# A change to a kernel

A Trainium2 kernel in Tile for eight cores. Each change is traced through the code before it is run; then its result is given, and at the end why.

## The inputs

From the reference program:

~~~python
kernel_name = 'mk_xattn_ffn_d1_seqx_r4_f8169c'
~~~

The reference program's inputs, by name, type and shape, before any split over the cores:

~~~text
x: bfloat16 [8, 256, 256]
ctx_1024: bfloat16 [8, 120, 256]
L0_ffn_w1_w: bfloat16 [1024, 256]
L0_ffn_w1_s: bfloat16 [1024]
L0_ffn_w2_w: bfloat16 [1024, 256]
L0_ffn_w2_s: bfloat16 [1024]
L0_ffn_h1_w: bfloat16 [1024, 1024]
L0_ffn_h1_s: bfloat16 [1024]
L0_ffn_h2_w: bfloat16 [1024, 1024]
L0_ffn_h2_s: bfloat16 [1024]
L0_ffn_w3_w: bfloat16 [256, 1024]
L0_ffn_w3_s: bfloat16 [256]
~~~

## The kernel

This version passes the check below.

~~~python
import concourse.bass as bass
import concourse.tile as tile
from concourse import mybir
from concourse.libnrt import (
    PhysicalAddress,
    get_dma_mask_from_physical,
    logical_to_physical_core_id,
)
ACT = mybir.ActivationFunctionType
ALU = mybir.AluOpType
BF16 = mybir.dt.bfloat16
F32 = mybir.dt.float32
F32R = mybir.dt.float32r
T = 256
H = 256
S = 120
F = 1024
EPS = 1e-5
def input_shard_spec():
    return {
        "x": (("core_a", "core_b", "hbm"), None, None),
        "ctx_1024": (("core_a", "core_b", "hbm"), None, None),
    }
def kernel(tc, ins, outs):
    nc = tc.nc
    out = outs[0][:].flatten_outer_dims()
    x = ins["x"][:].flatten_outer_dims()
    ctx = ins["ctx_1024"][:].flatten_outer_dims()
    w1, w2 = ins["L0_ffn_w1_w"][:], ins["L0_ffn_w2_w"][:]
    h1, h2, w3 = ins["L0_ffn_h1_w"][:], ins["L0_ffn_h2_w"][:], ins["L0_ffn_w3_w"][:]
    scales = [ins[f"L0_ffn_{n}_s"][:] for n in ("w1", "w2", "h1", "h2")]
    s3 = ins["L0_ffn_w3_s"][:]
    ET = mybir.EngineType
    with (
        tc.sbuf_pool(name="c", bufs=1) as cp,
        tc.sbuf_pool(name="wk", bufs=3) as wk,
        tc.psum_pool(name="ps", bufs=6) as pp,
        tc.psum_pool(name="py", bufs=1) as py,
        tc.manual_schedule(engines={ET.PE, ET.Activation, ET.DVE, ET.SP, ET.Pool}),
    ):
        xT = cp.tile([128, 2, T], BF16, name="xT")
        w2T = cp.tile([128, 2, F], BF16, name="w2T")
        W1P, H1P, H2P = (1024,), (384, 256, 384), (512, 512)
        w1T = [cp.tile([128, 2, n], BF16, name=f"w1T{i}") for i, n in enumerate(W1P)]
        h1T = [cp.tile([128, 8, n], BF16, name=f"h1T{i}") for i, n in enumerate(H1P)]
        h2T = [cp.tile([128, 8, n], BF16, name=f"h2T{i}") for i, n in enumerate(H2P)]
        w3T = cp.tile([128, 8, 256], BF16, name="w3T")
        x_sb = [cp.tile([128, H], BF16, name=f"x{j}") for j in range(2)]
        c_sb = cp.tile([S, H], BF16, name="c_sb")
        sc_n = cp.tile([128, 128], BF16, name="sc_n")
        s3b = cp.tile([128, H], BF16, name="s3b")
        def load_T(wT, w, i):
            lo = sum(t.shape[-1] for t in wT[:i])
            nc.sync.dma_start_transpose(out=wT[i][:], in_=w[lo : lo + wT[i].shape[-1], :])
        def out_blocks(wT):
            return [
                t[:, :, c : c + 128] for t in wT for c in range(0, t.shape[-1], 128)
            ]
        nc.sync.dma_start(out=c_sb[:], in_=ctx)
        nc.gpsimd.dma_start(out=x_sb[1][:], in_=x[128:256, :])
        nc.sync.dma_start(out=x_sb[0][:], in_=x[0:128, :])
        nc.sync.dma_start_transpose(out=w2T[:], in_=w2)
        for wT, w in ((w1T, w1), (h1T, h1), (h2T, h2)):
            for i in range(len(wT)):
                load_T(wT, w, i)
        nc.sync.dma_start_transpose(out=w3T[:], in_=w3)
        pid = nc.sync.partition_id()
        def load_scales():
            for q in range(4):
                nc.gpsimd.dma_start(
                    out=sc_n[q * 8 : (q + 1) * 8, :],
                    in_=scales[q].rearrange("(t p) -> t p", p=128),
                )
        ident = cp.tile([128, 128], BF16, name="ident")
        wz = cp.tile([128, 256], BF16, name="wz")
        nc.vector.memset(wz[:], 0.0)
        nc.vector.memset(ident[:], 1.0)
        nc.vector.memset(sc_n[:], 0.0)
        nc.gpsimd.affine_select(
            out=ident[:], in_=ident[:], compare_op=ALU.is_equal, fill=0.0,
            base=0, pattern=[[-1, 128]], channel_multiplier=1,
        )
        load_scales()
        identf = cp.tile([128, 128], F32, name="identf")
        nhalf = cp.tile([128, 1], F32, name="nhalf")
        nc.vector.memset(nhalf[:], -0.5)
        def norm_tiles(n):
            st = [cp.tile([128, 9], F32, name=f"st{n}{j}") for j in range(2)]
            for j in range(2):
                nc.vector.memset(st[j][:, 6:8], 0.0)
                nc.vector.memset(st[j][:, 8:9], H * EPS)
            mv = [cp.tile([128, 2], F32, name=f"mv{n}{j}") for j in range(2)]
            rs = [cp.tile([128, 1], F32, name=f"rs{n}{j}") for j in range(2)]
            return st, mv, rs
        def rstd(mv, rs):
            nc.gpsimd.tensor_tensor(out=rs[:], in0=mv[:, 1:2], in1=nhalf[:], op=ALU.pow)
        st1, mv1, rstd1 = norm_tiles(1)
        st2, mv2, rstd2 = norm_tiles(2)
        c_off = cp.tile([128, 128], BF16, name="c_off")
        nc.vector.memset(c_off[:], -1.0 / H)
        c_diag = cp.tile([128, 128], BF16, name="c_diag")
        nc.vector.tensor_scalar(
            out=c_diag[:], in0=ident[:], scalar1=-1.0 / H, scalar2=None, op0=ALU.add
        )
        nc.vector.tensor_copy(out=identf[:], in_=ident[:])
        tiny = cp.tile([128, 4], F32, name="tiny")
        def preload(func, i):
            nc.scalar.activation(out=tiny[:, i : i + 1], in_=wz[:, 0:1], func=func)
        def bank(name, dt=F32):
            return pp.tile([128, 512 if dt == F32 else 1024], dt, name=name, tag="mm")
        yq = [py.tile([128, 512], F32, name=f"yq{j}") for j in range(2)]
        y = [yq[j][:, :H] for j in range(2)]
        rb = [yq[1 - j][:, 256:384] for j in range(2)]
        def warm(ps, n, cols=256):
            for _ in range(n):
                nc.tensor.matmul(
                    ps[:, :cols], lhsT=wz[:, :128], rhs=wz[:, :cols], start=True, stop=True
                )
        preload(ACT.Gelu_apprx_tanh, 0)
        wps = bank("wps")
        warm(wps, 10)
        cjunk = cp.tile([S, H], BF16, name="cjunk")
        cmean = cp.tile([S, 1], F32, name="cmean")
        nc.vector.tensor_scalar(
            out=cjunk[:], in0=c_sb[:], scalar1=1.0 / H, scalar2=0.0, op0=ALU.mult, op1=ALU.add,
            accum_out=cmean[:],
        )
        cc = cp.tile([S, H], BF16, name="cc")
        nc.vector.tensor_scalar(
            out=cc[:], in0=c_sb[:], scalar1=cmean[:, 0:1], scalar2=None, op0=ALU.subtract
        )
        nc.vector.bn_stats(out=st1[0][:, 0:6], in_=x_sb[0][:])
        nc.vector.bn_aggr(out=mv1[0][:], in_=st1[0][:])
        rstd(mv1[0], rstd1[0])
        nc.vector.bn_stats(out=st1[1][:, 0:6], in_=x_sb[1][:])
        nc.vector.bn_aggr(out=mv1[1][:], in_=st1[1][:])
        rstd(mv1[1], rstd1[1])
        cT_ps = bank("cT_ps", BF16)
        z = [bank(f"z{j}") for j in range(2)]
        xT_ps = [z[j][:].bitcast(BF16)[:, :256] for j in range(2)]
        cT = cp.tile([128, 2, S], BF16, name="cT")
        A, B = slice(0, 128), slice(128, 256)
        half = (A, B)
        def x_T(j):
            for k in range(2):
                nc.tensor.transpose(xT_ps[j][:, half[k]], x_sb[j][:, half[k]], ident[:])
            if j == 1:
                nc.scalar.copy(
                    out=xT[:, :, half[j]], in_=xT_ps[j].rearrange("p (k t) -> p k t", k=2)
                )
        x_T(0)
        nc.scalar.copy(
            out=xT[:, :, A], in_=xT_ps[0].rearrange("p (k t) -> p k t", k=2)
        )
        for k in range(2):
            nc.tensor.transpose(cT_ps[:, k * 128 : k * 128 + S], cc[:, half[k]], ident[:S, :S])
        for k in range(2):
            nc.scalar.copy(out=cT[:, k, :], in_=cT_ps[:, k * 128 : k * 128 + S])
        x_T(1)
        def plain_x(j):
            nc.tensor.matmul(
                y[j], lhsT=ident[:], rhs=x_sb[j][:], start=True, stop=False,
                skip_group_check=True,
            )
        plain_x(0)
        yc = [bank(f"yc{j}") for j in range(2)]
        def centred_x(j, ks=(0, 1)):
            for k in ks:
                for q in range(2):
                    nc.tensor.matmul(
                        yc[j][:, half[k]], lhsT=(c_diag if q == 0 else c_off)[:],
                        rhs=xT[:, k if q == 0 else 1 - k, half[j]],
                        start=(k == 0 and q == 0), stop=False, skip_group_check=True,
                    )
        for j in range(2):
            for k in range(2):
                nc.tensor.matmul(
                    z[j][:, :S], lhsT=xT[:, k, half[j]], rhs=cT[:, k, :],
                    start=(k == 0), stop=(k == 1),
                )
            if j == 0:
                plain_x(1)
        centred_x(0)
        g = [cp.tile([128, S], F32, name=f"g{j}") for j in range(2)]
        hx = [cp.tile([128, S], BF16, name=f"hx{j}") for j in range(2)]
        hxT = [cp.tile([S, 128], BF16, name=f"hxT{j}") for j in range(2)]
        for j in range(2):
            nc.scalar.activation(
                out=g[j][:], in_=z[j][:, :S], func=ACT.Gelu_apprx_tanh, scale=rstd1[j][:, 0:1],
            )
        sc_all = cp.tile([128, 32], F32, name="sc_all")
        sc = [sc_all[:, :16], sc_all[:, 16:]]
        def scale_T():
            nc.tensor.matmul(
                scp, lhsT=sc_n[:], rhs=ident[:, :32], start=True, stop=True,
                skip_group_check=True,
            )
        def scale_copy():
            nc.vector.tensor_copy(out=sc_all[:], in_=scp)
        def hx_mul(j):
            nc.vector.scalar_tensor_tensor(
                out=hx[j][:], in0=z[j][:, :S], scalar=rstd1[j][:, 0:1],
                in1=g[j][:], op0=ALU.mult, op1=ALU.mult,
            )
        def hx_T(j):
            nc.tensor.transpose(hxT_ps[j][:S, :128], hx[j][:], ident[:])
        def hx_evac(j):
            if j == 1:
                nc.scalar.copy(out=hxT[j][:], in_=hxT_ps[j][:S, :128])
            else:
                nc.vector.tensor_copy(out=hxT[j][:], in_=hxT_ps[j][:S, :128])
        def centred_attn(j):
            for k in range(2):
                nc.tensor.matmul(
                    yc[j][:, half[k]], lhsT=cc[:, half[k]], rhs=hxT[j][:],
                    start=False, stop=True, skip_group_check=True,
                )
        def plain_attn(j):
            nc.tensor.matmul(
                y[j], lhsT=hxT[j][:], rhs=c_sb[:], start=False, stop=True,
                skip_group_check=True,
            )
        centred_x(1, (0,))
        hxT_ps = [bank(f"hxT_ps{j}", BF16) for j in range(2)]
        NR = 6
        raw, gate = [None] * 3, [None] * 3
        for ps, i in ((raw, 0), (raw, 1), (gate, 1), (gate, 0), (gate, 2), (raw, 2)):
            ps[i] = bank("raw" if ps is raw else "gate")
        hx_mul(0)
        hx_T(0)
        centred_x(1, (1,))
        hx_mul(1)
        hx_evac(0)
        scp = gate[2][:, :32]
        scale_T()
        scale_copy()
        hx_T(1)
        hx_evac(1)
        plain_attn(0)
        ycb = [cp.tile([128, 2, 128], BF16, name=f"ycb{j}") for j in range(2)]
        rsb = cp.tile([128, T], F32, name="rsb")
        nT = cp.tile([128, 2, T], BF16, name="nT")
        def spread(j):
            nc.tensor.matmul(
                rb[j], lhsT=rstd2[j][:].bitcast(F32R).to_broadcast([128, 128]),
                rhs=identf[:].bitcast(F32R),
                start=False, stop=True, skip_group_check=True,
            )
        def apply(j):
            for ks in ((slice(0, 1), slice(1, 2)), (slice(0, 2),))[j]:
                n = ks.stop - ks.start
                nc.vector.tensor_mul(
                    out=nT[:, ks, half[j]], in0=ycb[j][:, ks, :],
                    in1=rb[j].unsqueeze(1).to_broadcast([128, n, 128]),
                )
        def pair(banks, o):
            return banks[o // 2][:, (o % 2) * T : (o % 2 + 1) * T]
        def raw_mm(os_, j):
            for k in range(2):
                for o in os_:
                    nc.tensor.matmul(
                        pair(raw, o)[:, half[j]], lhsT=w2T[:, k, o * 128 : (o + 1) * 128],
                        rhs=ycb[j][:, k, :], start=(k == 0), stop=(k == 1),
                    )
        w1o = out_blocks(w1T)
        def gate_mm(dsts, c):
            for k in range(2):
                for o, ps in dsts:
                    nc.tensor.matmul(
                        ps[:, c], lhsT=w1o[o][:, k, :], rhs=nT[:, k, c],
                        start=(k == 0), stop=(k == 1),
                    )
        nc.vector.bn_stats(out=st2[0][:, 0:6], in_=y[0])
        centred_attn(0)
        for k in range(2):
            nc.scalar.copy(out=ycb[0][:, k, :], in_=yc[0][:, half[k]])
        centred_attn(1)
        nc.scalar.copy(
            out=ycb[1][:], in_=yc[1][:, :256].rearrange("p (k t) -> p k t", k=2)
        )
        preload(ACT.Silu, 2)
        nc.vector.bn_aggr(out=mv2[0][:], in_=st2[0][:])
        rstd(mv2[0], rstd2[0])
        plain_attn(1)
        nc.vector.bn_stats(out=st2[1][:, 0:6], in_=y[1])
        nc.vector.bn_aggr(out=mv2[1][:], in_=st2[1][:])
        rstd(mv2[1], rstd2[1])
        nc.gpsimd.dma_start(out=s3b[:], in_=s3.partition_broadcast(128))
        ev, od = (0, 2, 4), (1, 3, 5)
        raw_mm(ev, 0)
        raw_mm(od, 0)
        raw_mm((0, 2), 1)
        spread(0)
        apply(0)
        raw_mm((4, 1, 3), 1)
        raw_mm((5,), 1)
        spread(1)
        nc.scalar.copy(out=rsb[:, A], in_=rb[0])
        raw0 = cp.tile([128, 2 * T], F32, name="raw0_sb")
        nc.scalar.copy(out=raw0[:], in_=raw[0][:])
        apply(1)
        nc.vector.tensor_copy(out=rsb[:, B], in_=rb[1])
        for os_ in (ev, od):
            gate_mm([(o, pair(gate, o)) for o in os_], A)
        KO = (2, 3, 0, 1, 4, 5)
        for o in KO:
            gate_mm([(o, pair(gate, o))], B)
        mine = [cp.tile([128, H], BF16, name=f"mine{j}") for j in range(2)]
        every = [cp.tile([128, 7, H], BF16, name=f"every{j}") for j in range(2)]
        nc.gpsimd.memset(every[0][:], 0.0)
        f1 = cp.tile([128, 8, T], BF16, name="f1")
        slr = [cp.tile([128, T], BF16, name=f"slr{o}") for o in range(NR)]
        vr = [cp.tile([128, T], BF16, name=f"vr{o}") for o in range(NR)]
        def scaled_gate(o):
            nc.vector.scalar_tensor_tensor(
                out=vr[o][:], in0=(pair(raw, o) if o > 1 else raw0[:, o * T : (o + 1) * T]),
                scalar=sc[0][:, 8 + o : 9 + o], in1=rsb[:],
                op0=ALU.mult, op1=ALU.mult,
            )
        def product(o):
            (nc.gpsimd if o in (0, 5) else nc.vector).tensor_mul(
                out=f1[:, o, :], in0=vr[o][:], in1=slr[o][:]
            )
        for o in KO:
            nc.scalar.activation(
                out=slr[o][:], in_=pair(gate, o), func=ACT.Silu, scale=sc[0][:, o : o + 1]
            )
        for o in KO:
            scaled_gate(o)
            for p in {3: (2,), 0: (0, 3), 4: (1,), 5: (4, 5)}.get(o, ()):
                product(p)
        h1o, h2o = out_blocks(h1T), out_blocks(h2T)
        K1 = (2, 3, 0, 1, 4, 5, 6, 7)
        AB = slice(0, 256)
        def tile_mm(ps, src, wT, o, c, ks, order):
            for i in ks:
                k = order[i]
                nc.tensor.matmul(
                    ps[:, : c.stop - c.start],
                    lhsT=wT[o][:, k, :],
                    rhs=src[:, k, c], start=(i == 0), stop=(i == 7),
                )
        opened = {}
        for o in range(NR, 8):
            if o == 7:
                opened[0] = bank("ph")
                tile_mm(opened[0], f1, h1o, 0, AB, [0], K1)
            pab = bank("pab")
            gate_mm([(o, pab[:, :T])], slice(0, T))
            for k in range(2):
                nc.tensor.matmul(
                    pab[:, T:], lhsT=w2T[:, k, o * 128 : (o + 1) * 128], rhs=nT[:, k, :],
                    start=(k == 0), stop=(k == 1),
                )
            sl = wk.tile([128, T], F32, name="sl")
            nc.scalar.activation(
                out=sl[:], in_=pab[:, :T], func=ACT.Silu, scale=sc[0][:, o : o + 1]
            )
            nc.vector.scalar_tensor_tensor(
                out=f1[:, o, :], in0=pab[:, T:], scalar=sc[0][:, 8 + o : 9 + o], in1=sl[:],
                op0=ALU.mult, op1=ALU.mult,
            )
        preload(ACT.Gelu, 3)
        nc.gpsimd.memset(every[1][:], 0.0)
        w3s = cp.tile([128, 8, 256], BF16, name="w3s")
        for k in range(8):
            (nc.gpsimd if k in (5, 7) else nc.vector).tensor_mul(
                out=w3s[:, k, :], in0=w3T[:, k, :], in1=s3b[:]
            )
        def hidden(dst, src, wT, col, c, os_, first=(), order=range(8), pss=()):
            def evac(o, ps):
                nc.scalar.activation(
                    out=dst[:, o, c], in_=ps[:, : c.stop - c.start], func=ACT.Gelu,
                    scale=sc[1][:, col + o : col + o + 1],
                )
            pss = dict(pss)
            for blocks, ks in first:
                for o in blocks:
                    if o not in pss:
                        pss[o] = bank("ph")
                    tile_mm(pss[o], src, wT, o, c, ks, order)
                    if 7 in ks:
                        evac(o, pss[o])
            for o in os_:
                if o not in pss:
                    ps = bank("ph")
                    tile_mm(ps, src, wT, o, c, range(8), order)
                    evac(o, ps)
        f2 = cp.tile([128, 8, T], BF16, name="f2")
        f3 = cp.tile([128, 8, T], BF16, name="f3")
        CB = 192
        y1s = cp.tile([128, CB], F32, name="y1s")
        nc.vector.tensor_copy(out=y1s[:], in_=y[1][:, :CB])
        def last_A():
            for k in range(8):
                nc.tensor.matmul(
                    y[0], lhsT=f3[:, k, A], rhs=w3s[:, k, :],
                    start=False, stop=(k == 7), skip_group_check=True,
                )
            nc.vector.tensor_copy(out=mine[0][:], in_=y[0])
        def last_B():
            po = bank("po")
            dst = (po[:, :CB], y[1][:, CB:])
            cols = (slice(0, CB), slice(CB, H))
            def mm(i, k):
                nc.tensor.matmul(
                    dst[i], lhsT=f3[:, k, B], rhs=w3s[:, k, cols[i]],
                    start=(i == 0 and k == 0), stop=(k == 7), skip_group_check=True,
                )
            for i in range(2):
                for k in range(8):
                    mm(i, k)
            nc.vector.tensor_add(out=mine[1][:, :CB], in0=po[:, :CB], in1=y1s[:])
            nc.scalar.copy(out=mine[1][:, CB:], in_=y[1][:, CB:])
        b01 = (0, 1)
        b23, b03 = (2, 3), (0, 1, 2, 3)
        start1 = [((0,), [1]), ((1,), [0, 1])] + [(b01, [k]) for k in (2, 3)] + [((o,), range(4)) for o in b23]
        start1 += [(b03, [k]) for k in range(4, 8)]
        start2 = [(b01, range(7)), (b01, [7])]
        hidden(f2, f1, h1o, 0, AB, range(8), start1, K1, opened)
        hidden(f3, f2, h2o, 8, AB, range(6), start2)
        hidden(f3, f2, h2o, 8, A, (6, 7))
        last_A()
        hidden(f3, f2, h2o, 8, B, (6, 7))
        last_B()
        groups = ((1, 4), (4, 8))
        pieces = [(j, g) for j in range(2) for g in range(2)]
        with tc.collective(
            replica_groups=[list(range(8))], shared_outs=[e[:] for e in every],
            sems=len(pieces),
        ) as cc_:
            for arm in tc.SwitchCoreId([mybir.EngineType.Pool], n=128):
                rank = arm.logical % 8
                dst = logical_to_physical_core_id(arm.logical - rank)
                pa_ = PhysicalAddress.from_phys(dst)
                if rank == 0:
                    cc_.wait_entry_barrier(synchronizes=[e[:] for e in every])
                    for i, (j, g) in enumerate(pieces):
                        inc = 0
                        for r in range(*groups[g]):
                            src = logical_to_physical_core_id(arm.logical + r)
                            inc += bin(
                                get_dma_mask_from_physical(src, arm.pa.phys)
                            ).count("1")
                        cc_.wait_inc(
                            cc_.sems[i], inc,
                            acquire=[every[j][:, groups[g][0] - 1 : groups[g][1] - 1, :]],
                        )
                else:
                    for i, (j, g) in enumerate(pieces):
                        if not groups[g][0] <= rank < groups[g][1]:
                            continue
                        cc_.remote_dma(
                            every[j][:, rank - 1, :], mine[j][:],
                            remote_sem=cc_.sems[i], pid=pa_.pnc, routing_id=pa_.rid,
                            dma_engine_mask=get_dma_mask_from_physical(arm.pa.phys, dst),
                        )
        ov = out.rearrange("(r j p) h -> j p r h", r=8, j=2)
        first = pid == 0
        def store_own(j):
            nc.sync.dma_start(out=ov[j][:, 0, :], in_=mine[j][:], cond=first)
        def store(j, g):
            a, b = groups[g]
            nc.sync.dma_start(
                out=ov[j][:, a:b, :], in_=every[j][:, a - 1 : b - 1, :], cond=first
            )
        store_own(0)
        store(0, 0)
        store_own(1)
        store(0, 1)
        store(1, 0)
        store(1, 1)
~~~

## The check

Each version is built for the chip and then run in the instruction-level simulator with its race detector on. The run must end, and the outputs must be finite and agree with the reference within bounds. A version can fail by a data race, a semaphore race, a deadlock, NaN or inf, wrong values, a read of memory that it has not written, or a refusal by the build. The simulator fills memory that was never written with NaN and refuses most reads of bytes that still belong to an earlier tile. Tile gives a tile its slot at its first write; tiles of one tag take their slots in the order in which the code first writes them, while other ready work may be reordered; a deadlock over slots is found when the kernel is built. The race detector takes semaphore waits and drains, with what follows from them, as order. Queue order serves between TensorE's matmuls and transposes, except in the row-tile case below; on another engine it does not order a compute instruction's write after an earlier compute instruction's read, whatever the distance. It also counts as data races, when nothing orders them, two engines on one PSUM bank and 32-partition quadrant, reads included; two matmuls from different row tiles of one tiling mode into one bank and quadrant; and two Pool instructions in which different Q7 cores both read or both write the same 16 partitions, the cores being counted from each operand's start partition. A wait on an engine's compute instruction covers its earlier compute instructions. Most reads of SBUF or PSUM bytes last written under another tensor's name are refused, padding included.

## Change 1, to the kernel above

~~~diff
--- before.py
+++ after.py
@@ -135,6 +135,8 @@
         nc.vector.bn_stats(out=st1[1][:, 0:6], in_=x_sb[1][:])
         nc.vector.bn_aggr(out=mv1[1][:], in_=st1[1][:])
         rstd(mv1[1], rstd1[1])
+        every = [cp.tile([128, 7, H], BF16, name=f"every{j}") for j in range(2)]
+        nc.gpsimd.memset(every[0][:], 0.0)
         cT_ps = bank("cT_ps", BF16)
         z = [bank(f"z{j}") for j in range(2)]
         xT_ps = [z[j][:].bitcast(BF16)[:, :256] for j in range(2)]
@@ -306,29 +308,32 @@
         for o in KO:
             gate_mm([(o, pair(gate, o))], B)
         mine = [cp.tile([128, H], BF16, name=f"mine{j}") for j in range(2)]
-        every = [cp.tile([128, 7, H], BF16, name=f"every{j}") for j in range(2)]
-        nc.gpsimd.memset(every[0][:], 0.0)
         f1 = cp.tile([128, 8, T], BF16, name="f1")
         slr = [cp.tile([128, T], BF16, name=f"slr{o}") for o in range(NR)]
         vr = [cp.tile([128, T], BF16, name=f"vr{o}") for o in range(NR)]
         def scaled_gate(o):
-            nc.vector.scalar_tensor_tensor(
+            (nc.gpsimd if o < 2 else nc.vector).scalar_tensor_tensor(
                 out=vr[o][:], in0=(pair(raw, o) if o > 1 else raw0[:, o * T : (o + 1) * T]),
                 scalar=sc[0][:, 8 + o : 9 + o], in1=rsb[:],
                 op0=ALU.mult, op1=ALU.mult,
             )
         def product(o):
-            (nc.gpsimd if o in (0, 5) else nc.vector).tensor_mul(
+            (nc.gpsimd if o == 5 else nc.vector).tensor_mul(
                 out=f1[:, o, :], in0=vr[o][:], in1=slr[o][:]
             )
         for o in KO:
             nc.scalar.activation(
                 out=slr[o][:], in_=pair(gate, o), func=ACT.Silu, scale=sc[0][:, o : o + 1]
             )
-        for o in KO:
+        for o in (0, 1, 2, 3):
             scaled_gate(o)
-            for p in {3: (2,), 0: (0, 3), 4: (1,), 5: (4, 5)}.get(o, ()):
-                product(p)
+        product(2)
+        scaled_gate(4)
+        product(3)
+        product(0)
+        scaled_gate(5)
+        for o in (1, 4, 5):
+            product(o)
         h1o, h2o = out_blocks(h1T), out_blocks(h2T)
         K1 = (2, 3, 0, 1, 4, 5, 6, 7)
         AB = slice(0, 256)
~~~

### Trace

1. The diff, hunk by hunk.
 - Hunk 1 adds the list `every` (two tiles [128, 7, 256] BF16 in `cp`) and `nc.gpsimd.memset(every[0][:], 0.0)`, after `rstd(mv1[1], rstd1[1])`.
 - Hunk 2a deletes the same two lines from after the gate matmuls. Tags, shapes and names are unchanged.
 - Hunk 2b moves `scaled_gate(0)` and `scaled_gate(1)` from VectorE to GpSimd. They touch `raw0`, `sc_all`, `rsb`, `vr[0]` and `vr[1]`.
 - Hunk 2c moves `product(0)` from GpSimd to VectorE. `product(5)` stays on GpSimd.
 - Hunk 2d unrolls the loop over `KO` into a new order.

2. The moved allocation. Does `every` have a user between the old and new places, or a second definition left behind? The first later uses are `nc.gpsimd.memset(every[1][:], 0.0)` and `shared_outs=[e[:] for e in every]`. `H` is a module constant, and `every0` and `every1` are each made once. `cp` has bufs=1 and every tile has its own name, so the SBUF total does not change.

3. The moved memset on the Pool queue. Its neighbours are `rstd(mv1[1], rstd1[1])` in front and `rstd(mv2[0], rstd2[0])` behind. It writes 7·256 = 1792 bf16 elements per partition of a tile nobody has touched and reads nothing. All these operands start at partition 0, so core k serves partitions 16k to 16k+15 in each of them. No two Q7 cores meet on the same partitions.

4. Could a peer's write reach `every[0]` before its memset? Remote writes are issued inside `tc.collective`, where rank 0 calls `cc_.wait_entry_barrier(synchronizes=[e[:] for e in every])`. The memset now stands earlier in the program and still lies before that barrier, with `every[1]`'s memset unmoved. The collective's waits are unchanged: `pieces` still has 4 entries and the `inc` sums are the same.

5. Operands of `scaled_gate` on GpSimd. The Trainium skill's PSUM page says GpSimd can never touch PSUM, so is any operand there? For o = 0, `pair(raw, o) if o > 1 else raw0[:, 0:256]` picks `raw0`, which is `cp.tile([128, 2 * T], F32)`. For o = 1 it picks `raw0[:, 256:512]`. The scalar is `sc_all[:, 8:9]` or `sc_all[:, 9:10]`, F32 in SBUF; `in1` is `rsb`, F32 in SBUF; the output is `vr[o]`, BF16 in SBUF. The condition `o < 2` for the engine is the exact complement of `o > 1` for the PSUM read, so no PSUM operand goes to GpSimd.

6. Is the instruction itself one that GpSimd accepts? The shapes are [128, 256] with a [128, 1] scalar, and both ALU operations are `mult`. The kernel already runs `tensor_tensor` with `pow` and `tensor_mul` on GpSimd, but no `scalar_tensor_tensor` there. The skill does not say whether that opcode exists on Pool. No printed line forbids it; this point stays as residual risk.

7. Who writes the inputs? `raw0` is written by `nc.scalar.copy(out=raw0[:], in_=raw[0][:])`, after raw matmuls for both halves of o = 0 and 1. `rsb[:, A]` comes from ScalarE and `rsb[:, B]` from VectorE. `sc_all` comes from `scale_copy()`. Each is a tile write traced before the Pool read, so a dependency across engines is recorded and waited on. None of the three is rewritten later, so no write after read arises.

8. The new order by hand. The calls are:
 - Pool: scaled_gate 0, 1, then product 5.
 - VectorE: scaled_gate 2, 3, product 2, scaled_gate 4, product 3, product 0, scaled_gate 5, product 1, product 4.
 Is each product behind its `vr`? Product 2 follows vr2 and product 3 follows vr3. Product 0 needs vr0 from Pool, and product 1 needs vr1 from Pool. Product 4 follows vr4, and product 5 on Pool needs vr5 from VectorE. Each `vr[o]` is traced before its product, and the six products 2, 3, 0, 1, 4, 5 each occur once. Every `f1[:, o, :]` for o below 6 is written, with the same formula.

9. Does a cycle form between the two queues? Pool's scaled_gates wait only on ScalarE and VectorE work before this block. VectorE's product 0 waits for Pool's first instruction and product 1 for its second. Pool's product 5 waits for VectorE's scaled_gate 5, which stands behind product 0 and needs only vr0. Pool has finished vr0 before it reaches product 5. No cycle.

10. PSUM slots. Six banks hold raw[0..2] and gate[0..2]. raw[0] is released after the ScalarE copy to `raw0`, raw[1] after scaled_gate 3, and raw[2] after scaled_gate 5. The gate banks go after the Silu activations. The next banks are pab for o = 6, then opened[0], pab for o = 7, and further `ph` banks. The readers that release slots depend on raw and gate matmuls already issued, on Silu results and on Pool's two operations, none of which needs a later bank. `tile_mm(opened[0], f1, h1o, 0, AB, [0], K1)` reads k = 2, that is product 2, which does not wait on PE's later work. No deadlock over slots.

11. Bank conflicts. VectorE reads of raw[1] and raw[2] run beside ScalarE reads of gate banks, which are other banks. The Pool operations touch none. A new tile in a freed bank waits for its readers by the release.

12. VectorE hang rule. The skill's VectorE page concerns two SBUF inputs starting in different quadrants. The new VectorE `tensor_mul` for o = 0 reads vr0 and slr0, both starting at partition 0, so the condition is not met. Port contention with GpSimd costs only time.

13. Weighing. The riskiest new access is Pool's read of `raw0` and `rsb`. It is closed by both being SBUF tiles written whole, with recorded writers on ScalarE and VectorE. The cross-engine order around vr0, vr1 and vr5 has no cycle, and the values are unchanged. What remains is whether the build accepts the operation on Pool. The forecast is that the version passes.

Verdict before the run: it passes the check (chance of passing: 80 in 100).

### Result

The version was refused by the build.

~~~text
ValueError: I-356: Engine Pool is invalid for TensorScalarPtr instruction. Must be DVE. A scalar_tensor_tensor runs only on the Vector engine (DVE), and the compiler refuses the program. Use nc.vector.scalar_tensor_tensor
~~~

## Trying a fix

The message refuses a `scalar_tensor_tensor` (its TensorScalarPtr instruction) on engine Pool, because that operation runs only on DVE. The changed line `(nc.gpsimd if o < 2 else nc.vector).scalar_tensor_tensor(` sends `scaled_gate(0)` and `scaled_gate(1)` there. Step 6 left this point open as residual risk. The other printed calls of the operation, `hx_mul` and the `f1` write for o = 6 and 7, are on VectorE. This repair keeps the Pool work on `raw0` and `rsb` in an accepted form. `tensor_mul` already runs on Pool for `w3s`. The scale can move into products 0 and 1, which are on VectorE. This keeps one Pool instruction per gate, where scaling on Pool as well would add a second multiplication.

~~~diff
--- before.py
+++ after.py
@@ -313,10 +313,21 @@
         vr = [cp.tile([128, T], BF16, name=f"vr{o}") for o in range(NR)]
         def scaled_gate(o):
-            (nc.gpsimd if o < 2 else nc.vector).scalar_tensor_tensor(
-                out=vr[o][:], in0=(pair(raw, o) if o > 1 else raw0[:, o * T : (o + 1) * T]),
+            if o < 2:
+                nc.gpsimd.tensor_mul(
+                    out=vr[o][:], in0=raw0[:, o * T : (o + 1) * T], in1=rsb[:]
+                )
+                return
+            nc.vector.scalar_tensor_tensor(
+                out=vr[o][:], in0=pair(raw, o),
                 scalar=sc[0][:, 8 + o : 9 + o], in1=rsb[:],
                 op0=ALU.mult, op1=ALU.mult,
             )
         def product(o):
+            if o < 2:
+                nc.vector.scalar_tensor_tensor(
+                    out=f1[:, o, :], in0=vr[o][:], scalar=sc[0][:, 8 + o : 9 + o],
+                    in1=slr[o][:], op0=ALU.mult, op1=ALU.mult,
+                )
+                return
             (nc.gpsimd if o == 5 else nc.vector).tensor_mul(
                 out=f1[:, o, :], in0=vr[o][:], in1=slr[o][:]
~~~

Pool now receives only `tensor_mul` on SBUF tiles, and VectorE applies the scale, so the refusal goes. Each f1 block is still raw times rsb times scale times Silu; only the BF16 rounding of `vr[0]` and `vr[1]` falls before the scale, which barely moves the error. No tile or slot is added, and the cross-engine waits stay acyclic. The remaining risk is a fault elsewhere that the refusal hid, such as the moved memset. Chance of passing: 90 in 100.

The patched version was refused by the build.

~~~text
[INTERNAL_ERROR] [NCC_INLA001] Unhandled exception with message: === BIR verification failed ===
Reason: Instruction output is consumed by FP32r matmult I-294 but is not rounded to FP32r
Instruction: I-172
Opcode: TensorCopy
Instruction Source: (TensorCopy: I-172)Source Kernel "test_kernel:timed_kernel"File "kernel.py",line 105
~~~

### A second try, on top of the first

The first fault is gone: the Pool refusal no longer appears, and one that it hid shows. The new message says that TensorCopy I-172, line 105, feeds FP32r matmult I-294 without being rounded to FP32r. Line 105 is `nc.vector.tensor_copy(out=identf[:], in_=ident[:])`, which writes `identf` as F32; `spread` reads it through `identf[:].bitcast(F32R)`. A bitcast relabels bytes and rounds nothing. The change touched neither line, so why the unchanged kernel was accepted is not shown. `spread` has the same slip in `rstd2[j]`, which Pool's `pow` writes as F32. A repair must make producers and matmul agree on a type. Rounding at the writers would also need an FP32r output from Pool's `pow`; reading both operands as F32 in `spread` mends both at one place.

~~~diff
--- before.py
+++ after.py
@@ -245,6 +245,6 @@
         def spread(j):
             nc.tensor.matmul(
-                rb[j], lhsT=rstd2[j][:].bitcast(F32R).to_broadcast([128, 128]),
-                rhs=identf[:].bitcast(F32R),
+                rb[j], lhsT=rstd2[j][:].to_broadcast([128, 128]),
+                rhs=identf[:],
                 start=False, stop=True, skip_group_check=True,
             )
~~~

No FP32r matmul remains, so the rounding rule has nothing to apply to, and both operands are F32 as written. The product with the identity still spreads `rstd2` over all partitions. `start=False` meets clear bits in columns 256 to 384, so the result overwrites, and any further F32 passes add to it. The risks are an F32 matmul refusing the broadcast stationary operand, or another fault still hidden behind this refusal. Chance of passing: 77 in 100.

The patched version passed the check.

The run confirms that the build accepts both hunks and that the results stay within bounds; the patched version was not run on a chip. It cures both faults for the check, and adds no order. It gives up the FP32r form of `spread` and moves the scale of gates 0 and 1 to VectorE; one Pool multiplication per gate stays. "Pool now receives only `tensor_mul`" is false: `pow`, memsets and DMAs remain. "A repair must make" is too strong, since the unchanged kernel passed with this pair. That `rstd2` has "the same slip" is unconfirmed. Rounding at the writers is another place, untried.

## Why change 1 failed

The deciding rule comes from the first message: the operation belongs to the Vector engine, wherever its operands lie. Before the change `scaled_gate` used `nc.vector` for every `o`, which kept it within that rule.

The second message gives another rule, as it puts it for the TensorCopy here: an output that the FP32r matmul consumes has to be written rounded to FP32r. The copy into `identf` writes F32, and `spread` only relabelled those bytes. Neither the change nor the first patch edited these lines, and the unchanged kernel was accepted with them. The runs therefore show that reading both operands as F32 removes the objection, but not what made the verifier raise it in this version. The same pass does not show whether `rstd2` would have been refused as well, because both bitcasts went together.

On a chip. The build refuses this version, so no program exists and nothing reaches a chip.

The trace in hindsight. Step 6 asked the right question and left it open with "No printed line forbids it; this point stays as residual risk". The only support it cited was `tensor_tensor` and `tensor_mul`, which are different instructions; it listed the [128, 1] scalar but drew nothing from it, and the forecast kept the question as its one remaining risk at 80 in 100. The printed kernel gave a hint: its `scalar_tensor_tensor` calls, in `hx_mul`, `scaled_gate` and the `pab` loop, all go to `nc.vector`. That pattern is not proof, but it made the new opcode the riskiest item. Step 13 instead named the read of `raw0` and `rsb` as riskiest.

Step 5 is right about PSUM but does not settle engine legality. Step 8's order, step 9's absence of a cycle and step 10's slot argument were not tested by the version that the first message refused. The patched version keeps that call order, and its run supports them there. The trace did not look at the FP32r operands of `spread`, and nothing in the diff pointed to them.

To carry over. When a change moves an instruction to another engine, check that engine's support for that exact opcode as well as its operands' memory. A `scalar_tensor_tensor` moved from VectorE to GpSimd is refused by the build even with every operand in SBUF. A build refusal can also hide a second one, so a repair of the first is not yet a pass.
